# A change to a kernel

A Trainium2 kernel in Tile. Each change is traced through the code before it is run; then its result is given, and at the end why.

## The kernel

This version passes the check below.

~~~python
from contextlib import ExitStack
import concourse.bass as bass
import concourse.tile as tile
from concourse import mybir
from concourse.masks import make_identity
from concourse._compat import with_exitstack
F32 = mybir.dt.float32
BF16 = mybir.dt.bfloat16
FP8 = mybir.dt.float8e3
I32 = mybir.dt.int32
U32 = mybir.dt.uint32
AF = mybir.ActivationFunctionType
ALU = mybir.AluOpType
AX = mybir.AxisListType
P = 128
N_TOK, TOK_D = 32, 300
N_MH, EMB = 20, 64
ROW = EMB + 1
D1, D2, D3 = 1024, 512, 256
TOK_GROUP = 2
TOK_LAG = 3
TOK_BUFS = 6
WAKE = 16
BLOCK = 512
LAYER_TILES = 3
HALF = P // 2
N_SMALL = 3 * N_MH + 4
ONEHOT = 6
SPLIT = 7
PART = 3 * SPLIT
STEPS = -(-HALF // ONEHOT)
TABLE_PACE = 1.3
LAYER_TIME = 2.5
SMALL = ("o4", "e1", "e2", "e3", "o1", "o2", "o3")
WIDE_IN_FRONT = ("mh1", "mh3", "oh2")
G_COLS = 7 * ROW
IDX_MH = N_TOK
IDX_COLS = N_TOK + N_SMALL
@with_exitstack
def kernel_body(
    ctx: ExitStack,
    tc: tile.TileContext,
    idx: bass.AP,
    word: bass.AP,
    mh1: bass.AP,
    mh2: bass.AP,
    mh3: bass.AP,
    oh1: bass.AP,
    oh2: bass.AP,
    oh3: bass.AP,
    oh4: bass.AP,
    w1: bass.AP,
    b1: bass.AP,
    w2: bass.AP,
    b2: bass.AP,
    w3: bass.AP,
    b3: bass.AP,
    wd: bass.AP,
    bd: bass.AP,
    out: bass.AP,
):
    nc = tc.nc
    B = out.shape[0]
    NSUB, N = BLOCK // P, LAYER_TILES * P
    M1, M2, M3 = D1 // P, D2 // P, D3 // P
    tables = {"o4": oh4, "e1": mh1, "e2": mh2, "e3": mh3, "o1": oh1, "o2": oh2, "o3": oh3}
    slices, n_h = {}, 0
    for f in SMALL:
        n = -(-tables[f].shape[0] // P)
        slices[f] = (n_h, n_h + n)
        n_h += n
    tokp = ctx.enter_context(tc.tile_pool(name="tok", bufs=TOK_BUFS))
    const = ctx.enter_context(tc.tile_pool(name="const", bufs=1))
    idxp = ctx.enter_context(tc.tile_pool(name="idx", bufs=3))
    keyp = ctx.enter_context(tc.tile_pool(name="keys", bufs=1))
    scp = ctx.enter_context(tc.tile_pool(name="sc", bufs=2))
    ohp = ctx.enter_context(tc.tile_pool(name="onehot", bufs=2))
    cp = ctx.enter_context(tc.tile_pool(name="counts", bufs=2))
    gp = ctx.enter_context(tc.tile_pool(name="g", bufs=2))
    wp = ctx.enter_context(tc.tile_pool(name="wide", bufs=3))
    xsp = ctx.enter_context(tc.tile_pool(name="x_small", bufs=2))
    xtp = ctx.enter_context(tc.tile_pool(name="x_tok", bufs=2))
    hp = ctx.enter_context(tc.tile_pool(name="h", bufs=1))
    ps_h = ctx.enter_context(tc.tile_pool(name="ps_h", bufs=2, space=bass.MemoryType.PSUM))
    ps_c = ctx.enter_context(tc.tile_pool(name="ps_c", bufs=1, space=bass.MemoryType.PSUM))
    ps_g = ctx.enter_context(tc.tile_pool(name="ps_g", bufs=1, space=bass.MemoryType.PSUM))
    ps_v = ctx.enter_context(tc.tile_pool(name="ps_v", bufs=1, space=bass.MemoryType.PSUM))
    chunk_rows = [
        [(300, 428)],
        [(428, 556)],
        [(556, 684)],
        [(684, 748), (256, 300)],
        [(0, 128)],
        [(128, 256)],
    ]
    chunk_k = [sum(b - a for a, b in rows) for rows in chunk_rows]
    NK = len(chunk_rows)
    ident = const.tile([P, P], F32, name="ident")
    make_identity(nc, ident)
    ident_bf = const.tile([P, P], BF16, name="ident_bf")
    nc.vector.tensor_copy(ident_bf, ident)
    scale = const.tile([P, 3], F32, name="scale")
    nc.vector.memset(scale, 1.0)
    nc.vector.memset(scale[:, 0:1], 1.0 / N_MH)
    nc.vector.memset(scale[0:EMB, 1:2], 1.0 / N_MH)
    own = ps_v.tile([P, 512], F32, name="own")
    tok_sum = own[:, 128 : 128 + TOK_D]
    iota_i = keyp.tile([P, n_h], I32, name="iota_i", tag="low")
    nc.gpsimd.iota(iota_i, pattern=[[1, n_h]], base=0, channel_multiplier=0)
    iota_s = keyp.tile([P, n_h], BF16, name="iota_s", tag="keys")
    nc.vector.tensor_copy(iota_s, iota_i)
    nc.vector.tensor_copy(own[:, 0 : n_h // 2], iota_s.bitcast(F32))
    iota = own[:, 0 : n_h // 2].bitcast(BF16)
    first = const.tile([P, 2, N_SMALL], BF16, name="first")
    lookups = [("e1", N_MH), ("e2", N_MH), ("e3", N_MH), ("o1", 1), ("o2", 1), ("o3", 1), ("o4", 1)]
    at = 0
    for f, n in lookups:
        nc.vector.memset(first[:, :, at : at + n], slices[f][0])
        at += n
    terms = const.tile([P, n_h, 3 * ROW], BF16, name="terms")
    minus_half = const.tile([P, P], BF16, name="minus_half")
    nc.vector.tensor_single_scalar(minus_half, ident, -0.5, op=ALU.mult)
    def load_tables(part0, tag):
        raw = hp.tile([P, PART, ROW], F32, name="raw", tag=tag)
        for f in SMALL:
            table, (h0, h1) = tables[f], slices[f]
            full, rest = divmod(table.shape[0], P)
            a, b = max(h0, part0), min(h0 + full, part0 + PART)
            if a < b:
                nc.sync.dma_start(
                    out=raw[:, a - part0 : b - part0, :],
                    in_=table[(a - h0) * P : (b - h0) * P, :].rearrange("(h p) d -> p h d", p=P),
                )
            if rest and part0 <= h0 + full < part0 + PART:
                nc.vector.memset(raw[:, h0 + full - part0, :], 0.0)
                nc.sync.dma_start(out=raw[0:rest, h0 + full - part0, :], in_=table[full * P :, :])
        return raw
    def convert_tables():
        tags = ("even", "odd")
        parts = range(0, n_h, PART)
        raws = [load_tables(parts[k], tags[k]) for k in range(2)]
        yield
        pieces = []
        for k, part0 in enumerate(parts):
            for at in range(part0, min(part0 + PART, n_h), SPLIT):
                pieces.append((k, at, min(at + SPLIT, part0 + PART, n_h)))
        def term(p, c):
            _, a, b = pieces[p]
            return terms[:, a:b, c * ROW : (c + 1) * ROW]
        def rows(p):
            k, a, b = pieces[p]
            return raws[k][:, a - parts[k] : b - parts[k], :]
        def make(p, c):
            if c == 0:
                nc.scalar.activation(term(p, 0), rows(p), AF.Copy, scale=2.0)
                return
            _, a, b = pieces[p]
            left = ps_h.tile([P, SPLIT, ROW], F32, name="left", tag="ph")[:, 0 : b - a, :]
            nc.tensor.matmul(left, ident, rows(p), start=True, stop=False)
            for k in range(c):
                nc.tensor.matmul(left, minus_half, term(p, k), start=False, stop=(k == c - 1))
            nc.scalar.activation(term(p, c), left, AF.Copy, scale=2.0)
        for step in range(len(pieces) + 2):
            for c in (2, 1, 0):
                if 0 <= step - c < len(pieces):
                    make(step - c, c)
            k, _, b = pieces[min(max(step - 2, 0), len(pieces) - 1)]
            if step >= 2 and b in parts and k + 2 < len(parts):
                raws.append(load_tables(parts[k + 2], tags[k % 2]))
            yield 1
    w1_sb = const.tile([P, NK, D1], F32, name="w1_sb")
    w2_sb = const.tile([P, M1, D2], F32, name="w2_sb")
    w3_sb = const.tile([P, M2, D3], F32, name="w3_sb")
    wd_sb = const.tile([P, M3], F32, name="wd_sb")
    b1_sb = const.tile([P, M1], F32, name="b1_sb")
    b2_sb = const.tile([P, M2], F32, name="b2_sb")
    b3_sb = const.tile([P, M3], F32, name="b3_sb")
    bd_sb = const.tile([1, 1], F32, name="bd_sb")
    def load_weights():
        for k, rows in enumerate(chunk_rows):
            at = 0
            for a, b in rows:
                nc.sync.dma_start(out=w1_sb[at : at + b - a, k, :], in_=w1[a:b, :])
                at += b - a
        nc.sync.dma_start(out=w2_sb, in_=w2.rearrange("(k p) m -> p k m", p=P))
        nc.sync.dma_start(out=w3_sb, in_=w3.rearrange("(k p) m -> p k m", p=P))
        for sb, dram in ((wd_sb, wd), (b1_sb, b1), (b2_sb, b2), (b3_sb, b3), (bd_sb, bd)):
            nc.sync.dma_start(out=sb, in_=dram)
    n_groups = N_TOK // TOK_GROUP
    n_all = B // P * n_groups + TOK_LAG
    sums_of = {}
    token_indices = {}
    def add_up(t, q, rows):
        a, b = rows[:, 0:TOK_D], rows[:, TOK_D : 2 * TOK_D]
        if q == 0:
            nc.vector.tensor_add(tok_sum, a, b)
        else:
            nc.vector.tensor_add(tok_sum, tok_sum, a)
            to = tok_sum
            if q == n_groups - 1:
                to = sums_of[t] = gp.tile([P, TOK_D], F32, name="g_tok")
            nc.vector.tensor_add(to, tok_sum, b)
    def tokens():
        under_way = []
        for n in range(n_all):
            if n < n_all - TOK_LAG:
                t, q = divmod(n, n_groups)
                it = token_indices[t // NSUB][:, t % NSUB, :].bitcast(U32)
                rows = tokp.tile([P, TOK_GROUP * TOK_D], F32, name="tok_rows")
                for r in range(TOK_GROUP):
                    j = q * TOK_GROUP + r
                    nc.gpsimd.indirect_dma_start(
                        out=rows[:, r * TOK_D : (r + 1) * TOK_D],
                        out_offset=None,
                        in_=word,
                        in_offset=bass.IndirectOffsetOnAxis(ap=it[:, j : j + 1], axis=0),
                    )
                under_way.append((t, q, rows))
            if n >= TOK_LAG:
                add_up(*under_way.pop(0))
            yield 1
    def load_indices(blk):
        b0 = blk * BLOCK
        it = idxp.tile([P, NSUB, N_TOK], I32, name="it")
        nc.sync.dma_start(
            out=it, in_=idx[b0 : b0 + BLOCK, 0:N_TOK].rearrange("(s p) c -> p s c", p=P)
        )
        ix = keyp.tile([P, NSUB // 2, 2, N_SMALL], I32, name="ix")
        for s in range(NSUB):
            nc.sync.dma_start(
                out=ix[(s % 2) * HALF : (s % 2 + 1) * HALF, s // 2],
                in_=idx[b0 + s * P : b0 + (s + 1) * P, IDX_MH:IDX_COLS].rearrange(
                    "(f p) c -> p f c", p=HALF
                ),
            )
        token_indices[blk] = it
        return ix
    def lookup_keys(ix):
        pairs = NSUB // 2
        low = keyp.tile([P, pairs, 2, N_SMALL], I32, name="low", tag="low")
        nc.vector.tensor_single_scalar(low, ix, P - 1, op=ALU.bitwise_and)
        nc.vector.tensor_single_scalar(ix, ix, 7, op=ALU.logical_shift_right)
        keys = keyp.tile([P, pairs, 2, 2 * N_SMALL], BF16, name="keys", tag="keys")
        for r in range(pairs):
            view = keys[:, r].rearrange("p w (f c) -> p w f c", f=2)
            nc.vector.tensor_copy(view[:, 0], low[:, r])
            nc.vector.tensor_add(view[:, 1], ix[:, r], first)
        return keys
    def key_columns(keys):
        pairs = NSUB // 2
        pk = ps_h.tile([P, pairs, 2, P], BF16, name="pk", tag="ph")
        for r in range(pairs):
            for w in range(2):
                nc.tensor.transpose(pk[:, r, w, :], keys[:, r, w, :], ident_bf)
        sc = scp.tile([P, pairs, 2, 2, HALF, 2], BF16, name="sc")
        n = pairs * 2 * P
        nc.vector.tensor_copy(
            sc.rearrange("p r w t b d -> p (r w t b) d"),
            pk.rearrange("p r w b -> p (r w b)").unsqueeze(2).to_broadcast([P, n, 2]),
        )
        return sc
    def one_hots(sc, s, i):
        b = i * ONEHOT
        rows = min(ONEHOT, HALF - b)
        row1 = ohp.tile([P, ONEHOT, P], BF16, name="row1")
        slice1 = ohp.tile([P, ONEHOT, n_h], BF16, name="slice1")
        for w, (one, n) in enumerate(((row1, P), (slice1, n_h))):
            shape = [P, rows, n // 2, 2]
            nc.vector.tensor_tensor(
                one[:, 0:rows, :].rearrange("p i (n d) -> p i n d", d=2),
                iota[:, 0:n].rearrange("p (n d) -> p n d", d=2).unsqueeze(1).to_broadcast(shape),
                sc[:, s // 2, w, s % 2, b : b + rows, :].unsqueeze(2).to_broadcast(shape),
                ALU.is_equal,
            )
        return row1, slice1
    def counts(cnt, hot, i):
        b = i * ONEHOT
        rows = min(ONEHOT, HALF - b)
        n = rows // 2
        pc = ps_c.tile([P, 2, 2, 512], F32, name="pc")
        for k in range(rows):
            for f in range(2):
                half = slice(f * HALF, (f + 1) * HALF)
                at = k % n * n_h
                nc.tensor.matmul(
                    pc[:, f, k // n, at : at + n_h],
                    hot[0][half, k, :],
                    hot[1][half, k, :],
                    start=True,
                    stop=True,
                )
        nc.scalar.activation(
            cnt[:, :, b : b + rows, :].rearrange("l f (g k) h -> l f g (k h)", g=2),
            pc[:, :, :, 0 : n * n_h],
            AF.Copy,
            scale=0.5,
            saturate=False,
        )
    def small_sums(g, cnt):
        by_slice = cnt.rearrange("l f p h -> l (f p) h")
        for i in (0, 2, 4, 6):
            pair = SMALL[i : i + 2]
            pg = ps_g.tile([P, 2, 3 * ROW], F32, name="pg")
            for j, f in enumerate(pair):
                h0, h1 = slices[f]
                for h in range(h0, h1):
                    nc.tensor.matmul(
                        pg[:, j, :], by_slice[:, :, h], terms[:, h, :], start=(h == h0), stop=(h == h1 - 1)
                    )
                    yield 1
            at = i * ROW
            n = len(pair)
            nc.vector.tensor_reduce(
                g[:, at : at + n * ROW].rearrange("p (f d) -> p f d", f=n),
                pg[:, 0:n, :].rearrange("p f (c d) -> p f d c", c=3),
                AX.X,
                ALU.add,
            )
            yield None
    def wide_term(g):
        wide = wp.tile([P, 1], F32, name="wide")
        nc.vector.tensor_reduce(
            wide,
            g[:, EMB : EMB + 6 * ROW].rearrange("p (c d) -> p c d", d=2 * ROW)[:, :, 0:2],
            AX.XY,
            ALU.add,
        )
        nc.vector.tensor_add(g[:, EMB : EMB + 1], wide, g[:, G_COLS - 1 : G_COLS])
    class Block:
        def __init__(self, first, n):
            self.first, self.n, self.missing = first, n * P, 2 * n
            self.small = xsp.tile([P, 4, N], F32, name="x_small")
            self.wide = wp.tile([1, N], F32, name="wide_row")
            self.tok = None
        def columns(self, t):
            return slice((t - self.first) * P, (t - self.first + 1) * P)
        def add_small(self, t, g):
            at = self.columns(t)
            pt = ps_h.tile([P, 4, P], F32, name="pt", tag="ph")
            nc.tensor.transpose(pt[:, 3, :], g[:, 0:P], ident)
            for k in range(3):
                c = (1 + 2 * k) * ROW + 1
                nc.tensor.transpose(pt[:, k, :], g[:, c : c + P], ident)
            nc.vector.tensor_tensor(
                self.small[:, 0:3, at], pt[:, 0:3, :], scale.unsqueeze(2).to_broadcast([P, 3, P]), ALU.mult
            )
            nc.vector.tensor_copy(self.small[0:EMB, 3, at], pt[0:EMB, 3, :])
            nc.vector.tensor_copy(self.wide[:, at], pt[EMB : EMB + 1, 3, :])
        def add_tokens(self, t, g):
            if self.tok is None:
                self.tok = xtp.tile([P, 2, N], F32, name="x_tok")
            at = self.columns(t)
            rest = TOK_D - 2 * P
            pt = ps_h.tile([P, 3, P], F32, name="pt", tag="ph")
            for k in range(2):
                nc.tensor.transpose(pt[:, k, :], g[:, k * P : (k + 1) * P], ident)
            nc.tensor.transpose(pt[0 : EMB + rest, 2, :], g[:, TOK_D - rest - EMB : TOK_D], ident)
            nc.vector.tensor_single_scalar(self.tok[:, :, at], pt[:, 0:2, :], 1.0 / N_TOK, op=ALU.mult)
            nc.vector.tensor_single_scalar(
                self.small[EMB : EMB + rest, 3, at], pt[EMB : EMB + rest, 2, :], 1.0 / N_TOK, op=ALU.mult
            )
        def chunk(self, k):
            x = self.small[:, k, :] if k < 4 else self.tok[:, k - 4, :]
            return x[: chunk_k[k], 0 : self.n]
    def layer(dst, weights, bias, srcs, n_out):
        n = srcs[0].shape[-1]
        for m in range(n_out):
            ph = ps_h.tile([P, N], F32, name="ph", tag="ph")
            for k, src in enumerate(srcs):
                nc.tensor.matmul(
                    ph[:, 0:n],
                    weights[: src.shape[0], k, m * P : (m + 1) * P],
                    src,
                    start=(k == 0),
                    stop=(k == len(srcs) - 1),
                )
                if k < len(srcs) - 1:
                    yield 1
            nc.scalar.activation(dst[:, m, 0:n], ph[:, 0:n], AF.Relu, bias=bias[:, m : m + 1])
            yield 1
        yield None
    def mlp(block):
        n = block.n
        h1 = hp.tile([P, M1, N], F32, name="h1", tag="odd")
        yield from layer(h1, w1_sb, b1_sb, [block.chunk(k) for k in range(NK)], M1)
        h2 = hp.tile([P, M2, N], F32, name="h2", tag="even")
        yield from layer(h2, w2_sb, b2_sb, [h1[:, k, 0:n] for k in range(M1)], M2)
        h3 = hp.tile([P, M3 + 1, N], F32, name="h3", tag="odd")
        yield from layer(h3, w3_sb, b3_sb, [h2[:, k, 0:n] for k in range(M2)], M3)
        po = ps_h.tile([1, N], F32, name="po", tag="ph")
        for k in range(M3):
            nc.tensor.matmul(
                po[:, 0:n], wd_sb[:, k : k + 1], h3[:, k, 0:n], start=(k == 0), stop=(k == M3 - 1)
            )
        y = h3[0:1, M3, 0:n]
        nc.vector.tensor_add(y, po[:, 0:n], block.wide[:, 0:n])
        nc.scalar.activation(y, y, AF.Sigmoid, bias=bd_sb)
        b0 = block.first * P
        nc.sync.dma_start(out=out[b0 : b0 + n, :].rearrange("n o -> o n"), in_=y)
        yield M3
    class Paced:
        def __init__(self, gen, size=1):
            self.gen, self.size, self.done = gen, size, 0
        def to(self, size):
            begun = self.done
            while self.done < size:
                work = next(self.gen, self)
                if work is self or (work is None and self.done > begun):
                    return
                self.done += (work or 0) * self.size
        def finish(self):
            for _ in self.gen:
                pass
    def sums_by_step(gen):
        done, n_pairs = 0, 4
        n_first = slices["e1"][1] - slices["o4"][0]
        n_second = slices["e3"][1] - slices["e2"][0]
        for i in range(STEPS):
            steps = STEPS - (n_pairs - 1)
            upto = n_first + -(-n_second * i // steps)
            for work in gen:
                if work is None:
                    break
                done += work
                if n_first < done < n_first + n_second and done == upto:
                    break
            yield done
    tiles = B // P
    n_steps = tiles * STEPS + WAKE
    mlp_work = NK * M1 + M1 * M2 + M2 * M3 + M3
    sizes = [LAYER_TILES] * (tiles // LAYER_TILES - 1) + [2, 1, 1, 1]
    assert sum(sizes) == tiles
    ends = [n for k, size in enumerate(sizes) for n in [sum(sizes[: k + 1])] * size]
    block_of, waiting = {}, []
    def ready(t):
        return max(-(-(n_groups * (t + 1) + TOK_LAG) * n_steps // n_all) + 1, (t + 2) * STEPS + 1)
    def transpose(add, t, g):
        if t not in block_of:
            n = ends[t] - t
            block = Block(t, n)
            block_of.update({t + k: block for k in range(n)})
        block = block_of[t]
        add(block, t, g)
        block.missing -= 1
        return None if block.missing else block
    ctx.enter_context(tc.manual_schedule())
    ix = load_indices(0)
    toks = Paced(tokens())
    tables_on_chip = convert_tables()
    next(tables_on_chip)
    tables_on_chip = Paced(tables_on_chip)
    sc = key_columns(lookup_keys(ix))
    hot = one_hots(sc, 0, 0)
    layers, before, g = None, None, None
    for step in range(n_steps):
        t, i = divmod(step, STEPS)
        s = t % NSUB
        if i == 0:
            if g is not None:
                wide_term(g)
                waiting.append((step + 1, Block.add_small, t - 2, g))
            sums = g = None
            if 1 <= t <= tiles:
                g = gp.tile([P, G_COLS], F32, name="g")
                sums = sums_by_step(small_sums(g, cnt))
            if t < tiles:
                if s == 0 and t:
                    sc = next_sc
                cnt = cp.tile([P, 2, HALF, n_h], FP8, name="cnt", tag="counts")
        if t < tiles:
            hot_now = hot
            if s == 1 and i == 0 and t + NSUB < tiles:
                ix = load_indices(t // NSUB + 1)
            if s == 2 and i == 0 and t + NSUB < tiles + 1:
                next_keys = lookup_keys(ix)
            if i < STEPS - 1:
                hot = one_hots(sc, s, i + 1)
            elif t + 1 < tiles:
                hot = one_hots(next_sc if s == NSUB - 1 else sc, (s + 1) % NSUB, 0)
            counts(cnt, hot_now, i)
            tables_on_chip.to(TABLE_PACE * (step - 2))
            if t == 1 and i == STEPS - 1:
                load_weights()
        if waiting and step >= waiting[0][0]:
            block = transpose(*waiting.pop(0)[1:])
            if block:
                if layers:
                    layers.finish()
                layers = Paced(mlp(block), LAYER_TIME * block.n / P)
                last = block.first + block.n // P
                begin, left = step, (ready(ends[last] - 1) if last < tiles else n_steps) - step
        known = set(sums_of)
        toks.to(n_all * (step + 1) / n_steps)
        for k in set(sums_of) - known:
            waiting.append((step + 2, Block.add_tokens, k, sums_of.pop(k)))
        if s == 2 and i == 1 and t + NSUB < tiles + 1:
            next_sc = key_columns(next_keys)
        ahead = 0
        if sums:
            done = next(sums)
            ahead = n_h * (i + 1) / STEPS - done
        if layers:
            layers.to(mlp_work * layers.size * (step + 1 - begin) / left + ahead)
    layers.finish()
    for _, *what in waiting:
        block = transpose(*what)
    Paced(mlp(block)).finish()
def kernel(**inputs):
    import numpy as np
    import concourse.bacc as bacc
    from concourse.bass_utils import run_bass_kernel_spmd
    a = {k: np.asarray(v) for k, v in inputs.items()}
    def w(name):
        return a["L0_rec_" + name]
    batch = a["r_token_idx"].shape[0]
    indices = [a["r_token_idx"], a["r_mh1_idx"], a["r_mh2_idx"], a["r_mh3_idx"]]
    indices += [a[f"r_oh{i}_idx"][:, None] for i in (1, 2, 3, 4)]
    laid = {"idx": np.concatenate(indices, axis=1), "word_emb": w("word_emb")}
    for t in ("mh1", "mh2", "mh3", "oh1", "oh2", "oh3", "oh4"):
        row = [w("emb_" + t), w("wide_" + t)]
        laid[t] = np.concatenate(row[::-1] if t in WIDE_IN_FRONT else row, axis=1)
    for i in (1, 2, 3):
        laid[f"W{i}"] = w(f"W{i}")
        laid[f"b{i}"] = w(f"b{i}").reshape(-1, P).T
    laid["Wd"] = w("Wd").reshape(-1, P).T
    laid["bd"] = w("bd").reshape(1, 1)
    nc = bacc.Bacc("TRN2", target_bir_lowering=False, num_devices=1)
    arrays, args = {}, []
    for name, x in laid.items():
        x = np.ascontiguousarray(x)
        arrays[f"in_{name}_dram"] = x
        args.append(
            nc.dram_tensor(
                f"in_{name}_dram", x.shape, mybir.dt.from_np(x.dtype), kind="ExternalInput"
            ).ap()
        )
    args.append(nc.dram_tensor("out_0_dram", (batch, 1), F32, kind="ExternalOutput").ap())
    with tile.TileContext(nc) as tc:
        kernel_body(tc, *args)
    r = run_bass_kernel_spmd(nc, [arrays], core_ids=[0])
    return r.results[0]["out_0_dram"]
~~~

## The check

Each version is built for the chip and then run in the instruction-level simulator with its race detector on. The run must end, and the outputs must be finite and agree with the reference within bounds. A version can fail by a data race, a semaphore race, a deadlock, NaN or inf, wrong values, a read of memory that it has not written, or a refusal by the build. The simulator fills memory that was never written with NaN and refuses most reads of bytes that still belong to an earlier tile. Tile gives a tile its slot at its first write; tiles of one tag take their slots in the order in which the code first writes them, while other ready work may be reordered; a deadlock over slots is found when the kernel is built. The race detector takes semaphore waits and drains, with what follows from them, as order. Queue order serves between TensorE's matmuls and transposes, except in the row-tile case below; on another engine it does not order a compute instruction's write after an earlier compute instruction's read, whatever the distance. It also counts as data races, when nothing orders them, two engines on one PSUM bank and 32-partition quadrant, reads included; two matmuls from different row tiles of one tiling mode into one bank and quadrant; and two Pool instructions in which different Q7 cores both read or both write the same 16 partitions, the cores being counted from each operand's start partition. A wait on an engine's compute instruction covers its earlier compute instructions. Most reads of SBUF or PSUM bytes last written under another tensor's name are refused, padding included.

## Change 1, to the kernel above

~~~diff
--- before.py
+++ after.py
@@ -20,7 +20,7 @@
 TOK_GROUP = 2
 TOK_LAG = 3
 TOK_BUFS = 6
-WAKE = 16
+WAKE = 24
 BLOCK = 512
 LAYER_TILES = 3
 HALF = P // 2
@@ -30,6 +30,7 @@
 PART = 3 * SPLIT
 STEPS = -(-HALF // ONEHOT)
 TABLE_PACE = 1.3
+RATE = 1.04
 LAYER_TIME = 2.5
 SMALL = ("o4", "e1", "e2", "e3", "o1", "o2", "o3")
 WIDE_IN_FRONT = ("mh1", "mh3", "oh2")
@@ -406,7 +407,7 @@
             while self.done < size:
                 work = next(self.gen, self)
                 if work is self or (work is None and self.done > begun):
-                    return
+                    return work is self
                 self.done += (work or 0) * self.size
         def finish(self):
             for _ in self.gen:
@@ -431,9 +432,8 @@
     sizes = [LAYER_TILES] * (tiles // LAYER_TILES - 1) + [2, 1, 1, 1]
     assert sum(sizes) == tiles
     ends = [n for k, size in enumerate(sizes) for n in [sum(sizes[: k + 1])] * size]
-    block_of, waiting = {}, []
-    def ready(t):
-        return max(-(-(n_groups * (t + 1) + TOK_LAG) * n_steps // n_all) + 1, (t + 2) * STEPS + 1)
+    block_of, waiting, todo = {}, [], []
+    rate = RATE * mlp_work * LAYER_TIME / STEPS
     def transpose(add, t, g):
         if t not in block_of:
             n = ends[t] - t
@@ -451,7 +451,7 @@
     tables_on_chip = Paced(tables_on_chip)
     sc = key_columns(lookup_keys(ix))
     hot = one_hots(sc, 0, 0)
-    layers, before, g = None, None, None
+    share, g = 0, None
     for step in range(n_steps):
         t, i = divmod(step, STEPS)
         s = t % NSUB
@@ -484,11 +484,7 @@
         if waiting and step >= waiting[0][0]:
             block = transpose(*waiting.pop(0)[1:])
             if block:
-                if layers:
-                    layers.finish()
-                layers = Paced(mlp(block), LAYER_TIME * block.n / P)
-                last = block.first + block.n // P
-                begin, left = step, (ready(ends[last] - 1) if last < tiles else n_steps) - step
+                todo.append(Paced(mlp(block), LAYER_TIME * block.n / P))
         known = set(sums_of)
         toks.to(n_all * (step + 1) / n_steps)
         for k in set(sums_of) - known:
@@ -499,12 +495,16 @@
         if sums:
             done = next(sums)
             ahead = n_h * (i + 1) / STEPS - done
-        if layers:
-            layers.to(mlp_work * layers.size * (step + 1 - begin) / left + ahead)
-    layers.finish()
+        if todo:
+            share += rate
+            if todo[0].to(share + ahead):
+                share -= todo.pop(0).done
+        else:
+            share = 0
     for _, *what in waiting:
-        block = transpose(*what)
-    Paced(mlp(block)).finish()
+        todo.append(Paced(mlp(transpose(*what))))
+    for layers in todo:
+        layers.finish()
 def kernel(**inputs):
     import numpy as np
     import concourse.bacc as bacc
~~~

### Trace

**Step 1. The hunks.**
- `WAKE` 16 to 24: lengthens `n_steps`, so token sums and the main loop are spread over more steps.
- `RATE = 1.04`: a number used by the pacing.
- `Paced.to` returns `work is self`: True on exhaustion, False on a `None` boundary, None when the size is reached.
- `ready` goes; `todo` and `rate` come.
- `layers, before, g` becomes `share, g`.
- A complete block is appended to `todo` instead of forcing `layers.finish()`. This touches the order of reads of `x_small`, `x_tok`, `wide_row`, `h1`, `h2`, `h3` and `ph`.
- The per-step call takes `todo[0]` with a running `share`.
- The tail transposes everything waiting, then finishes all of `todo`.

**Step 2. Constants.** `STEPS = ceil(64/6) = 11`. `mlp_work = 6*8 + 8*4 + 4*2 + 2 = 90`. `rate = 1.04*90*2.5/11 = 21.27` per step. The assert on `sizes` needs `tiles` = 2 mod 3, and blocks of four tiles need a multiple of 4: 8, 20, 32 and so on. The batch size is not printed; 32 tiles (4096 rows) is used below. Then `n_steps = 352 + 24 = 376` and `n_all = 32*16 + 3 = 515`. Sizes are nine 3s, then 2, 1, 1, 1: block 8 holds tiles 24–26, block 9 holds 27–28, and blocks 10, 11 and 12 hold tiles 29, 30 and 31.

**Step 3. `Paced.to` return value.** Can a block be popped early? `None` from `layer` gives `work is self` = False. Reaching the size falls out of the loop with None. Only exhaustion gives True. After the last `yield M3`, `done` is 90*size, and the pop subtracts exactly that. A block costs 675 for three tiles, 450 for two and 225 for one. This closes on `return work is self`. The callers of `toks` and `tables_on_chip` ignore the value.

**Step 4. The tail.** Could `transpose` return None and give `mlp(None)`? The token sum of tile 31 needs item 514, reached at step 375 (515*376/376 = 515), and is appended with threshold 377. Small 31 is appended at 11*33 = 363. Token 30 needs 515*(s+1)/376 > 498, so s = 363, threshold 365. Steps 364 and 365 pop these. Only token 31 is left, and it completes block 12. The tail has one item and no None.

**Step 5. Tables against `h1`.** `raw` shares the tags "even" and "odd" with `h1` and `h2`. `iota[:, 0:P]` needs `n_h >= 128`, and three count groups of `n_h` in 512 columns give `n_h <= 170`, so there are at most about 25 pieces plus 2. At 1.3 per step they are emitted by about step 23. The first block completes when token 2 is popped, near step 38. The order holds.

**Step 6. Live inputs of the MLP.** The removed `layers.finish()` made the earlier block's reads precede the later block's start. What bounds the blocks now? `xsp` has `bufs=2`, and `Block.__init__` creates `x_small`, first written in `add_small`. Block k+2 therefore takes the slot of block k, whose last readers are the 48 matmuls of layer 1 through `chunk(k)`, k < 4, for m up to 7. The slot is sure to come free if layer 1 of block k is emitted before the first small write of block k+2.

**Step 7. First and middle trips.** Small t is appended at 11*(t+2) and popped one step later at the earliest. Token t is summed at the first s above about 11.68t + 12.14, and popped two steps later. Block 0 is ready near 38; layer 1 costs 360, 17 steps, so it ends near 55; block 2's first small (tile 6) comes at 89. Block 7 is ready at 283 (token 23 at 281) and ends near 315. Block 8 is ready at 318 (token 26 at 316). Arrivals are 33 to 35 steps apart and service takes 31.7, so the queue empties and `share = 0`. These blocks are safe.

**Step 8. The last blocks.** Block 8 begins at step 318 and costs 675. By pace alone it needs 32 steps, to 349. Token 28 is summed at 340 and popped at 342, so block 9 enters `todo` behind block 8, and nothing finishes block 8. Small 29 is pending from 341 and popped at 343. It reuses block 8's slot: layer 1 of block 8 needs 360, and `share` after step 342 is 25*21.27 = 532, so that is safe. Token 29 is summed at 351 and popped at 353. Small 30 is appended at 352 and popped at 354. That creates block 11, whose `x_small` needs block 9's slot; block 10 holds the other.

**Step 9. How far is block 9 before step 354?** From 318 through 353 there are 36 additions: 765.7. Less 675 leaves about 91 for block 9, while its layer 1 needs 48*5 = 240. Could `ahead` fill the gap? At step 353, t = 32 and i = 1, so `ahead` is at most `2*n_h/11`, under 31 even with nothing done. That gives at most 122 of 240. Layer 1 stops about halfway, so matmuls reading block 9's `small` are written after `add_small` for tile 30.

**Step 10. Does this resolve itself?** The body is under `tc.manual_schedule()`, so the written order is presumably kept on each engine; the builder's handling is not printed. VectorE's `self.small[:, 0:3, at]` write for tile 30 waits for the release of block 9's tile. That release waits for TensorE matmuls emitted in later steps. Before them on TensorE stand the matmuls of `counts`, which need later `one_hots` from VectorE, behind the blocked write. VectorE is strict FIFO (the Trainium skill's TensorE page on queue depths), and MATMULs keep program order. That is a cycle over the slot.

**Step 11. Other tile counts and places.** With 20 tiles the same tail appears: the two-tile block waits behind a three-tile block, and the second single tile arrives about 12 steps after it becomes ready. Tile 31 at step 364 would also want block 10's slot, with block 10 not yet begun. `h1`, `h2` and `h3` stay in order because `todo` runs blocks one at a time. `wide_row` has three slots and is also strained by step 364.

**Step 12. Weighing.** Pacing, pops and tail are sound. The met fault is the third live `x_small` at step 354, with its predecessor's readers written afterwards. Forecast: a slot deadlock found at build. The remaining doubt is whether the scheduler may move the later matmuls ahead.

Verdict before the run: it deadlocks (chance of passing: 13 in 100).

### Result

The version deadlocked.

~~~text
DeadlockException: Deadlock detected!
Tile tok_rows_70381 (needed by I-70384, InstDMACopy from kernel.py::213) is waiting for a slot of tag 'tok_rows' (without tag= or offset=, a tile's tag is its name) of pool 'tok' (bufs=6); all of that tag's slots are held by tok_rows_70230, tok_rows_70252, tok_rows_70261, tok_rows_70305, tok_rows_70343, tok_rows_70372.
Tile x_small_70295 (needed by I-70302, InstTensorTensor from kernel.py::345) is waiting for a slot of tag 'x_small' (without tag= or offset=, a tile's tag is its name) of pool 'x_small' (bufs=2); all of that tag's slots are held by x_small_68697, x_small_69787.
Tile pt_70337 (needed by I-70338, InstMatmult from kernel.py::357) is waiting for a slot of tag 'ph' of pool 'ps_h' (bufs=2); all of that tag's slots are held by ph_70330, pt_70297.
If the tiles on a line above must be live at the same time, raise bufs= for their tag or give some of them another tag.
  line 538, in kernel: with tile.TileContext(nc) as tc:
~~~

## Trying a fix

Steps 8 to 10 found this. `x_small_70295`, first written at line 345 in `add_small`, is the third live block input; `bufs=2` is held by `x_small_68697` and `x_small_69787`. The `tok_rows` and `ph` lines follow from it. Layer 1 of the block two back must be written first.

~~~diff
--- before.py
+++ after.py
@@ -483,4 +483,13 @@
                 load_weights()
         if waiting and step >= waiting[0][0]:
+            u = waiting[0][2]
+            if todo and u not in block_of:
+                newer = 0 if block_of[u - 1].missing else 1
+                while len(todo) > newer + 1:
+                    old = todo.pop(0)
+                    old.finish()
+                    share -= mlp_work * old.size
+                if len(todo) > newer:
+                    todo[0].to(NK * M1 * todo[0].size)
             block = transpose(*waiting.pop(0)[1:])
             if block:
~~~

Before a block is created, every block older than its predecessor has layer 1 written, and all but the newest of those are finished. At step 354 block 9 reaches 240; at step 364 block 9 finishes and block 10 reaches 120. That also frees `x_tok` and the three `wide_row` slots. No buffer is added. The forced work leaves `share` behind or negative, which only delays later work until the tail. The remaining risk is a different hidden fault in the longer tail. Chance of passing: 90 in 100.

The patched version passed the check.

The run confirms that the order of the code no longer deadlocks; the patched version was not run on a chip. The patch cures the fault. Of the three `wide_row` slots it secures only the one that the new block takes, that of the block three back. It gives up even pacing at the short last blocks. The forecast's "step 354" and "step 364" rest on the trace's guess of 32 tiles; with 128, which the message's numbers suggest, they are likely 1409 and 1420.

## Why change 1 failed

The deciding rule is the stated check's: a tile takes its slot at its first write, and tiles of one tag are first written in written order. So the last read of the tile whose slot is wanted has to be written early enough that nothing before it waits behind the blocked write. Before the change `layers.finish()`, run when the next block was complete, supplied this; pacing by `rate` alone does not.

On a chip. The build stops while the instructions are being ordered, so no program exists and nothing reaches a chip.

The trace in hindsight. The cause was right, by steps 6, 8 and 9; the 32 tiles of step 2 were a guess.
Step 5, "when token 2 is popped, near step 38", and step 7, "Block 0 is ready near 38": small 2 comes last, at step 45.
Step 6, "first written in `add_small`", and step 7's first write at 89: `add_tokens` also writes `self.small`, for tile 6 at step 85.
Step 6, "the 48 matmuls of layer 1 through `chunk(k)`, k < 4": 48 is the whole layer; 32 of them read `x_small`.
Step 10, "Before them on TensorE stand the matmuls of `counts`": at step 354 `t` equals `tiles`, so `if t < tiles` emits none; the message shows the `ph` slots instead.
Step 11, "about 12 steps": with 20 tiles it is 14, from 208 to 222.
The result settles step 12's doubt about moving the matmuls ahead.

To carry over. When a forced finish before the next block is replaced by a paced queue, count for each new block, the short last ones above all, whether the last read of the tile whose slot it takes is written before the new block's first write, or at least where nothing that it needs, and nothing in front of it on its engine, waits behind that write. Run that count for the real tile number, or for several if it is not printed.
